# A change to a kernel

A Trainium2 kernel in raw Bass. Each change is traced through the code before it is run; then its result is given, and at the end why.

## The reference

~~~python
import numpy as np
import jax
import jax.numpy as jnp
def _softmax(x, axis=-1):
    return jax.nn.softmax(x, axis=axis)
def _gelu(x):
    return jax.nn.gelu(x, approximate=True)
def _silu(x):
    return jax.nn.silu(x)
def _sigmoid(x):
    return jax.nn.sigmoid(x)
def _layernorm(x, axis=-1, eps=1e-05):
    m = jnp.mean(x, axis=axis, keepdims=True)
    v = jnp.var(x, axis=axis, keepdims=True)
    return (x - m) / jnp.sqrt(v + eps)
def _scatter_add(tgt, idx, src, axis=0):
    return tgt.at[idx].add(src)
def _segment_sum(src, seg, n):
    return jax.ops.segment_sum(src, seg, n)
kernel_name = 'mk_macaron_d1_jaxref_r8_ffa20f'
def setup_inputs(seed: int=0):
    np.random.seed(seed)
    _w = jnp.asarray
    def _L0_attn_setup():
        import jax, jax.numpy as jnp
        import numpy as np
        B, S, E, H = (2, 256, 128, 16)
        D = E // H
        key = jax.random.key(seed)
        ks = jax.random.split(key, 8)
        hidden_states = jax.random.normal(ks[0], (B, S, E), dtype=jnp.float32)
        Wq = jax.random.normal(ks[1], (E, E), dtype=jnp.float32) * 0.02
        Wk = jax.random.normal(ks[2], (E, E), dtype=jnp.float32) * 0.02
        Wv = jax.random.normal(ks[3], (E, E), dtype=jnp.float32) * 0.02
        bq = jnp.zeros((E,), jnp.float32)
        bk = jnp.zeros((E,), jnp.float32)
        bv = jnp.zeros((E,), jnp.float32)
        eye = jnp.eye(E, dtype=jnp.float32)
        Wfq = eye + jax.random.normal(ks[4], (E, E), dtype=jnp.float32) * 0.02
        Wfk = eye + jax.random.normal(ks[5], (E, E), dtype=jnp.float32) * 0.02
        bfq = jnp.zeros((E,), jnp.float32)
        bfk = jnp.zeros((E,), jnp.float32)
        return dict(hidden_states=hidden_states, Wq=Wq, bq=bq, Wk=Wk, bk=bk, Wv=Wv, bv=bv, Wfq=Wfq, bfq=bfq, Wfk=Wfk, bfk=bfk)
    _L0_attn_in = _L0_attn_setup()
    def _L0_ffn_setup():
        import jax, jax.numpy as jnp
        import numpy as np
        E = 32
        K = 4
        H = 128
        F = 128
        LIMIT = 7.0
        ALPHA = 1.702
        EPS = 1e-05
        def _rmsnorm(x, scale):
            t = x * jax.lax.rsqrt(jnp.mean(x * x, axis=-1, keepdims=True) + EPS)
            return t * scale
        def _swiglu(h):
            glu = jnp.minimum(h[..., ::2], LIMIT)
            lin = jnp.clip(h[..., 1::2], -LIMIT, LIMIT)
            return glu * jax.nn.sigmoid(ALPHA * glu) * (lin + 1.0)
        key = jax.random.key(seed)
        ks = jax.random.split(key, 8)
        B, S = (1, 128)
        x = jax.random.normal(ks[0], (B, S, H), dtype=jnp.float32)
        norm_scale = jnp.ones((H,), dtype=jnp.float32)
        gate_w = jax.random.normal(ks[1], (E, H), dtype=jnp.float32) * 0.02
        gate_b = jnp.zeros((E,), dtype=jnp.float32)
        w1 = jax.random.normal(ks[2], (E, 2 * F, H), dtype=jnp.float32) * 0.02
        b1 = jnp.zeros((E, 2 * F), dtype=jnp.float32)
        w2 = jax.random.normal(ks[3], (E, H, F), dtype=jnp.float32) * 0.02
        b2 = jnp.zeros((E, H), dtype=jnp.float32)
        return {'x': x, 'norm_scale': norm_scale, 'gate_w': gate_w, 'gate_b': gate_b, 'w1': w1, 'b1': b1, 'w2': w2, 'b2': b2}
    _L0_ffn_in = _L0_ffn_setup()
    _d = {'L0_attn_hidden_states': _L0_attn_in['hidden_states'], 'L0_attn_Wq': _L0_attn_in['Wq'], 'L0_attn_bq': _L0_attn_in['bq'], 'L0_attn_Wk': _L0_attn_in['Wk'], 'L0_attn_bk': _L0_attn_in['bk'], 'L0_attn_Wv': _L0_attn_in['Wv'], 'L0_attn_bv': _L0_attn_in['bv'], 'L0_attn_Wfq': _L0_attn_in['Wfq'], 'L0_attn_bfq': _L0_attn_in['bfq'], 'L0_attn_Wfk': _L0_attn_in['Wfk'], 'L0_attn_bfk': _L0_attn_in['bfk'], 'L0_ffn_norm_scale': _L0_ffn_in['norm_scale'], 'L0_ffn_gate_w': _L0_ffn_in['gate_w'], 'L0_ffn_gate_b': _L0_ffn_in['gate_b'], 'L0_ffn_w1': _L0_ffn_in['w1'], 'L0_ffn_b1': _L0_ffn_in['b1'], 'L0_ffn_w2': _L0_ffn_in['w2'], 'L0_ffn_b2': _L0_ffn_in['b2']}
    _x0 = _d['L0_attn_hidden_states']
    _d['L0_attn_hidden_states'] = jax.random.normal(jax.random.fold_in(jax.random.key(seed), 1), (16, 256, 128), dtype=_x0.dtype)
    del _x0
    return _d
def reference(L0_attn_hidden_states, L0_attn_Wq, L0_attn_bq, L0_attn_Wk, L0_attn_bk, L0_attn_Wv, L0_attn_bv, L0_attn_Wfq, L0_attn_bfq, L0_attn_Wfk, L0_attn_bfk, L0_ffn_norm_scale, L0_ffn_gate_w, L0_ffn_gate_b, L0_ffn_w1, L0_ffn_b1, L0_ffn_w2, L0_ffn_b2):
    def _L0_attn_ref(hidden_states, Wq, bq, Wk, bk, Wv, bv, Wfq, bfq, Wfk, bfk):
        import jax, jax.numpy as jnp
        import numpy as np
        B, S, E, H = (2, 256, 128, 16)
        D = E // H
        b, s, e = hidden_states.shape
        d = e // H
        q = jax.nn.softmax((hidden_states @ Wq.T + bq) @ Wfq.T + bfq, axis=-1)
        k = jax.nn.softmax((hidden_states @ Wk.T + bk) @ Wfk.T + bfk, axis=-1)
        v = hidden_states @ Wv.T + bv
        split = lambda t: t.reshape(b, s, H, d).transpose(0, 2, 1, 3)
        q, k, v = (split(q), split(k), split(v))
        scores = jnp.einsum('bhsd,bhtd->bhst', q, k)
        probs = scores / jnp.sum(scores, axis=-1, keepdims=True)
        ctx = jnp.einsum('bhst,bhtd->bhsd', probs, v)
        return ctx.transpose(0, 2, 1, 3).reshape(b, s, e)
    def _L0_ffn_ref(x, norm_scale, gate_w, gate_b, w1, b1, w2, b2):
        import jax, jax.numpy as jnp
        import numpy as np
        E = 32
        K = 4
        H = 128
        F = 128
        LIMIT = 7.0
        ALPHA = 1.702
        EPS = 1e-05
        def _rmsnorm(x, scale):
            t = x * jax.lax.rsqrt(jnp.mean(x * x, axis=-1, keepdims=True) + EPS)
            return t * scale
        def _swiglu(h):
            glu = jnp.minimum(h[..., ::2], LIMIT)
            lin = jnp.clip(h[..., 1::2], -LIMIT, LIMIT)
            return glu * jax.nn.sigmoid(ALPHA * glu) * (lin + 1.0)
        B, S, _ = x.shape
        t = _rmsnorm(x, norm_scale)
        g = t @ gate_w.T + gate_b
        tf = t.reshape(-1, H)
        gf = g.reshape(-1, E)
        T = tf.shape[0]
        vals, idx = jax.lax.top_k(gf, K)
        w = jax.nn.softmax(vals, axis=-1)
        combine = jnp.zeros((T, E), dtype=tf.dtype).at[jnp.arange(T)[:, None], idx].add(w)
        h1 = jnp.einsum('th,efh->tef', tf, w1) + b1
        h = _swiglu(h1)
        hw = h * combine[:, :, None]
        out = jnp.einsum('tef,ehf->th', hw, w2) + combine @ b2
        return x + out.reshape(B, S, H)
    x = L0_attn_hidden_states
    x = x + 0.5 * _L0_ffn_ref(_layernorm(x, axis=-1), L0_ffn_norm_scale, L0_ffn_gate_w, L0_ffn_gate_b, L0_ffn_w1, L0_ffn_b1, L0_ffn_w2, L0_ffn_b2)
    x = x + _L0_attn_ref(_layernorm(x, axis=-1), L0_attn_Wq, L0_attn_bq, L0_attn_Wk, L0_attn_bk, L0_attn_Wv, L0_attn_bv, L0_attn_Wfq, L0_attn_bfq, L0_attn_Wfk, L0_attn_bfk)
    x = x + 0.5 * _L0_ffn_ref(_layernorm(x, axis=-1), L0_ffn_norm_scale, L0_ffn_gate_w, L0_ffn_gate_b, L0_ffn_w1, L0_ffn_b1, L0_ffn_w2, L0_ffn_b2)
    return x
_drawn_inputs = setup_inputs
def setup_inputs(seed=0):
    import zlib
    import numpy as np
    out = dict(_drawn_inputs(seed))
    spreads = {'L0_attn_bq': (0.0, 0.1),
     'L0_attn_bk': (0.0, 0.1),
     'L0_attn_bv': (0.0, 0.1),
     'L0_attn_bfq': (0.0, 0.1),
     'L0_attn_bfk': (0.0, 0.1),
     'L0_ffn_norm_scale': (1.0, 0.2),
     'L0_ffn_gate_b': (0.0, 0.1),
     'L0_ffn_b1': (0.0, 0.1),
     'L0_ffn_b2': (0.0, 0.1)}
    factors = {}
    for name, (base, spread) in spreads.items():
        noise = np.random.default_rng([zlib.crc32(name.encode()), seed]).standard_normal(out[name].shape)
        drawn = base * np.exp(spread * noise) if base else spread * noise
        out[name] = jnp.asarray(drawn.astype(out[name].dtype))
    for name, factor in factors.items():
        out[name] = (out[name] * factor).astype(out[name].dtype)
    return out
~~~

## The kernel

This version passes the check below. Parts that the changes do not touch are left out, as marked.

~~~python
from contextlib import ExitStack
import concourse.bass as bass
from concourse import mybir
P = 128
H = 128
NTOK = 4096
NTILE = NTOK // P
NCHUNK = 2
CT = NTILE // NCHUNK
NE = 32
TOPK = 4
PAIRS = CT * TOPK
GT = 4
EW = 3 * H
ST = -(-(CT * TOPK + NE - 1) // (2 * GT)) * 2 * GT
NG = ST // GT
GW = GT * H
SLOTS = ST * P
# ... lines 19 to 24 left out
NRG = CT // GT
# ... lines 26 to 28 left out
NGF = NCHUNK * NG
# ... lines 30 to 35 left out
STORE_LAG = 6
# ... lines 37 to 39 left out
ACT = mybir.ActivationFunctionType
F32 = mybir.dt.float32
# ... lines 42 to 47 stand in the diff
        body(k, k % 2, k // 2)
    for first, stop, run in ((lead, cut or n, body), (cut or n, n, late)):
# ... lines 50 to 58 left out
def wait_count(eng, sem, count):
    if not isinstance(count, int) or count > 0:
        eng.wait_ge(sem, count)
def build(nc, x, wq, bq, wk, bk, wvT, bv, wfqT, bfq, wfkT, bfk,
          nscale, gwT, gate_b, w12T, b1, b2, out, xs, ys):
    with ExitStack() as ctx:
        def sb(name, shape, dt=F32):
            return ctx.enter_context(nc.sbuf_tensor(name, shape, dt))
# ... lines 67 to 76 stand in the diff
        swish = sb("swish", [P, 2, GW])
        hid = sb("hid", [P, 2, GW])
        hidT = sb("hidT", [P, 2, GW])
        yrow = sb("yrow", [P, 2, GW])
# ... lines 81 to 83 left out
        before = sb("before", [P, P], BF16)
        ones = sb("ones", [P, P], BF16)
# ... lines 86 to 95 left out
        gb_f = sb("gb_f", [96, NE])
# ... lines 97 to 103 stand in the diff
        wq_s = sb("wq_s", [P, H])
        wk_s = sb("wk_s", [P, H])
        wfq_s = sb("wfq_s", [P, H])
        wfk_s = sb("wfk_s", [P, H])
# ... lines 108 to 114 stand in the diff
        dif = sb("dif", [P, CT])
        var = sb("var", [P, CT])
        vq = sb("vq", [P, 2 * CT])
        rs = sb("rs", [P, 2 * CT])
        nshift = sb("nshift", [P, CT])
# ... lines 120 to 138 left out
        pos_a = sb("pos_a", [P, PAIRS], I32)
        pos_b = sb("pos_b", [P, PAIRS], I32)
        row = sb("row", [P, NCHUNK * PAIRS], I32)
        dlog = sb("dlog", [P, PAIRS])
        elog = sb("elog", [P, PAIRS])
# ... lines 144 to 150 stand in the diff
        ssum = sb("ssum", [P, 2, 4])
        vext = sb("vext", [P, 2, 2, H + 2])
        qT = hidT[:, 1].rearrange("p (s n) -> p s n", s=2)
        kvd = sb("kvd", [P, 2, KVW])
        weightsT = [[glulin[:, 0].rearrange("p s n -> p (s n)"), glulin[:, 1].rearrange("p s n -> p (s n)")],
                    [xT[:].rearrange("p s n -> p (s n)"), hidT[:].rearrange("p s n -> p (s n)")]]
        drec = sb("drec", [P, 2, NHEAD])
# ... lines 158 to 165 stand in the diff
        SPAN = PS[0:NE, 4, 2:3]
        BASE = PS[:, 4, 4:4 + NE]
        EID = PS[0:1, 4, 64:64 + ST]
        EXPERT = PS[:, 7, 384:384 + NE]
        WTOP = [PS[:, 5, 256 + c * PAIRS:256 + (c + 1) * PAIRS] for c in range(NCHUNK)]
        KV = PS[:, 6, 0:H + 2]
        CTX = PS[:, 7, 0:2 * KVW].rearrange("p (a n) -> p a n", a=2)
        x_loaded = [sem(f"x_loaded{g}") for g in range(NRG)]
# ... lines 174 to 189 left out
        u_done = sem("u_done")
        u2_done = sem("u2_done")
# ... lines 192 to 196 left out
        b2_done = sem("b2_done")
        b2_added = sem("b2_added")
        uT_done = sem("uT_done")
# ... lines 200 to 214 left out
        scattered = [sem(f"scattered{c}") for c in range(NCHUNK)]
        xrow_loaded = [sem(f"xrow_loaded{r}") for r in range(2)]
# ... lines 217 to 223 stand in the diff
        swish_ready = sem("swish_ready")
        hid_ready = sem("hid_ready")
        hidT_ready = sem("hidT_ready")
        yrow_ready = sem("yrow_ready")
# ... lines 228 to 251 left out
        based = sem("based")
# ... lines 253 to 259 stand in the diff
        ZW = PAIRS // 2 * H
# ... lines 261 to 268 left out
        def _(sp):
# ... lines 270 to 273 left out
            sp.dma_start(scale_col[:], nscale).then_inc(router_loaded, 16)
# ... lines 275 to 281 left out
            for c in range(NCHUNK):
# ... lines 283 to 286 left out
                if c == 0:
# ... lines 288 to 290 left out
                    sp.dma_start(W[:], w12T).then_inc(w_loaded, 16)
                    for dst, src in ((wq_s, wq), (wk_s, wk), (wfq_s, wfqT), (wfk_s, wfkT)):
                        sp.dma_start(dst[:], src).then_inc(attn_loaded, 16)
                    sp.dma_start(qkvW[:, 2 * H:3 * H], wvT).then_inc(attn_loaded, 16)
                    sp.dma_start(bqk_s[:, 0:1], bq).then_inc(attn_loaded, 16)
                    sp.dma_start(bqk_s[:, 1:2], bk).then_inc(attn_loaded, 16)
                    for n, src in enumerate((bfq, bfk, bv)):
                        sp.dma_start(abias_f[:, n * H:(n + 1) * H], src.partition_broadcast(96)).then_inc(attn_loaded, 16)
                    sp.wait_ge(bias_ready, 2)
                    for q in range(3):
                        sp.dma_start(b1_3[q:q + 1, :].rearrange("o (e n) -> o e n", n=2 * H),
# ... lines 302 to 310 stand in the diff
                    sp.dma_start(ys_v[c][bass.ds(k, 1)].rearrange("g p n -> (g p) n"), yrow[:, r, :])\
                        .then_inc(yrow_stored[r], 16)
                lead = STORE_LAG + 2
                held = {1: (NG - 5, NG - 4), 2: (NG - 3,), 3: (NG - 2,), 4: (NG - 1,)}
                for c in range(NCHUNK):
                    if c:
                        store(c - 1, NG - STORE_LAG, (NG - STORE_LAG) % 2)
                    sp.wait_ge(scattered[c], 16 * PAIRS * (f + 1))
                    for k in range(lead):
                        load(c, k, k % 2)
                        if k >= STORE_LAG:
                            store(c, k - STORE_LAG, (k - STORE_LAG) % 2)
                        for n in held.get(k, ()) if c else ():
                            store(c - 1, n, n % 2)
# ... lines 325 to 332 left out
            for c in range(NCHUNK):
                for g in range(NCG):
                    sp.wait_ge(b2_added, NCHUNK + c + 1)
# ... lines 336 to 345 left out
        def _(pool):
            made = [0]
            def step(ins):
                made[0] += 1
                ins.then_inc(const_step, 1)
# ... lines 351 to 385 left out
            for q in range(NRG):
# ... lines 387 to 391 left out
                with nc.allow_low_precision(reason="sums of at most one 1, then of at most four"):
# ... lines 393 to 396 left out
                    if q < NRG - 1:
# ... lines 398 to 400 left out
                        pool.wait_ge(halves_ready, q + 1)
# ... lines 402 to 416 stand in the diff
                if 20 <= i < 32 and (i - 20) % 3 == 0:
                    pool.wait_ge(mask_ready, NRG + (i - 20) // 3 + 1)
                elif i == 31:
# ... lines 420 to 428 left out
                elif i == 58:
                    pool.wait_ge(b2_done, 1)
                elif i == 61:
                    pool.wait_ge(b2_added, 1)
            def keep_to_attention(c, i):
                ph = NCHUNK + c
                k, part = divmod((i - 9 - 2 * c) * 355 // 100, 10)
# ... lines 436 to 439 left out
                elif i == 47 or i == 49:
                    pool.wait_ge(logits_done, ph * NRG + (i - 45) // 2)
                elif 53 <= i < 53 + 2 * NRG and i % 2:
                    pool.wait_ge(mask_ready, ph * NRG + (i - 51) // 2)
                elif i == 61:
                    pool.wait_ge(counted, ph + 1)
            def keep_to_b2(i):
                if i == 16:
                    pool.wait_ge(b2_copied, 4 * NCHUNK)
                elif i == 20 or i == 24:
# ... lines 450 to 461 stand in the diff
                        pool.wait_ge(rows_ready, GT)
                    for k in range(TOPK):
                        if c:
                            keep_to_experts(ph // NCHUNK, 0, t * TOPK + k)
                        elif ph:
                            keep_to_attention(1, t * TOPK + k)
                        else:
                            keep_to_front(t * TOPK + k)
# ... lines 470 to 476 stand in the diff
                for r in range(2):
                    pool.wait_ge(yrow_stored[r], 16 * (NG // 2) * (ph + 1))
# ... lines 479 to 481 left out
                for t in range(CT):
                    if ph and t % CG == 0:
                        pool.wait_ge(combined, PAIRS * (ph - 1) + TOPK * (t + CG))
# ... lines 485 to 504 left out
        def _(act):
# ... lines 506 to 509 left out
            def route(ph, n):
# ... lines 511 to 522 stand in the diff
                    act.wait_ge(router_loaded, 16 * NROUTER)
                for q in range(NRG):
                    Q = ph * NRG + q
                    act.wait_ge(uT_done, Q + 1)
                    wait_count(act, logits_done, Q - 1)
# ... lines 528 to 533 stand in the diff
                    if t in SCALAR_TILES:
                        act.wait_ge(u_done, CT // 2 * ph + SCALAR_TILES.index(t) + 1)
                    else:
                        act.wait_ge(u2_done, CT // 2 * ph + VECTOR_TILES.index(t) + 1)
                    a.activation(xt, xt, ACT.Identity, scale=bscale[:, t:t + 1], bias=bshift[:, t:t + 1])\
                        .then_inc(base_done, 1)
# ... lines 540 to 617 stand in the diff
                    for j in range(4):
                        step(i * 4 + (8 + j), j % 2, i * 2 + (8 + j) // 2)
                seam()
                for k in range(NG + 3, NG + 8):
# ... lines 622 to 626 left out
            def attention(c, n):
# ... lines 628 to 636 left out
                def step(k, r, m):
                    s = 1 - r
                    if live(k, -1, NB):
                        norm_rows(k + 1, s)
                    if live(k, 0, NB):
                        act.wait_ge(qkv_turned, k + (a0 + 1))
                        a.activation(aT[:, r, :], PS[:, 0, 0:2 * H], ACT.Copy).then_inc(aT_ready, 1)
                    if live(k, 2, NB):
                        act.wait_ge(qkv_turned, k + (a0 + 1))
                        wait_count(act, ctx_kv_done, k + (b0 - 2))
                        a.activation(qT[:, r, :], PS[:, 1, 0:2 * H], ACT.Copy).then_inc(qT_ready, 1)
                    if live(k, 1, NB):
                        act.wait_ge(nmax_ready, k + n0)
                        wait_count(act, ctx_kv_done, k + (b0 - 2))
                        for i in range(4):
                            a.activation(esm[:, s, i, :], PS[:, 2 + 2 * s + i // 2, (i % 2) * H:(i % 2 + 1) * H], ACT.Exp,
                                         bias=nmax[:, s, i:i + 1], accum_out=ssum[:, s, i:i + 1]).then_inc(esm_ready, 1)
                    if c == 0 and live(k, 1, NB):
                        act.wait_ge(srec_ready, k + n0)
                        for i in range(2):
                            a.activation(vext[:, s, i, 0:H], PS[:, 2 + 2 * s + i, 2 * H:3 * H], ACT.Copy,
                                         scale=vext[:, s, i, H:H + 1]).then_inc(v_copied, 1)
# ... lines 659 to 662 left out
            def shifted_w1(k, r, m):
                act.wait_ge(shift_done, k + 1)
                a.activation(w1_pair(k), TP[r].rearrange("p (e n) -> p e n", e=2), ACT.Copy).then_inc(w_ready, 1)
            sweep(act, 0, NE // 2, 0, shifted_w1)
            def add_b2(f):
                for c in range(NCHUNK):
                    act.wait_ge(b2_turned, f * NCHUNK + c + 1)
                    for i in range(2):
                        a.activation(weightsT[c][i], PS[:, 2 * i:2 * i + 2, :].rearrange("p b n -> p (b n)"), ACT.Copy)\
                            .then_inc(b2_copied, 1)
            add_b2(0)
            experts(0)
            for c in range(NCHUNK):
                attention(c, NCHUNK + 2 * c)
                route(NCHUNK + c, NCHUNK + 2 * c + 1)
# ... lines 678 to 680 left out
        def _(dve):
# ... lines 682 to 687 left out
            def stats(t, c):
                v.bn_stats(st[:, bass.ds(t * 6, 6)], X[:, bass.ds(t * H, H)]).then_inc(stats_done[c], 1)
# ... lines 690 to 705 left out
            def route(ph, n, between=None):
                c = ph % NCHUNK
                normalise(c, 1 if ph < NCHUNK else 3, n, slice(CT, 2 * CT))
# ... lines 709 to 719 stand in the diff
                if ph == 0:
# ... lines 721 to 724 left out
                for q in range(NRG):
                    Q = ph * NRG + q
                    tiles = range(q * GT, (q + 1) * GT)
                    dve.wait_ge(logits_done, Q + 1)
# ... lines 729 to 838 left out
            class Combine:
                def __init__(self, t, r, m, c, f):
                    self.t, self.r, self.m, self.c, self.f, self.ph = t, r, m, c, f, f * NCHUNK + c
                def add(self, j):
# ... lines 843 to 848 left out
                    v.scalar_tensor_tensor(xt, YG[:, bass.ds(t * TOPK + j, 1), :].rearrange("p o h -> p (o h)"),
                                           wtop[:, bass.ds(t * TOPK + (self.c * PAIRS + j), 1)], xt,
                                           ALU.mult, ALU.add).then_inc(combined, 1)
                def stats(self):
# ... lines 853 to 859 stand in the diff
                    def add(j):
                        if adding:
                            adding.add(j)
                    add(0)
                    if live(k, 1, NGF):
                        dve.wait_ge(multiplied, k + m0)
                        wait_count(dve, swish_ready, k + (g0 - 2))
                        v.tensor_scalar(glu[:, s, :].rearrange("p (q f) -> p q f", q=GT), h1[:, 0],
                                        LIMIT, None, ALU.min).then_inc(glu_ready, 1)
                    add(1)
                    if live(k, 1, NGF):
                        wait_count(dve, hid_ready, k + (g0 - 2))
                        v.tensor_scalar(lin[:, s, :].rearrange("p (q f) -> p q f", q=GT), h1[:, 1],
                                        -LIMIT, LIMIT, ALU.max, ALU.min).then_inc(lin_ready, 1)
                    add(2)
                    if live(k, 1, NGF):
# ... lines 876 to 882 stand in the diff
                    if adding and f == 0:
                        adding.stats()
# ... lines 885 to 895 left out
                for k in range(COMB_A + 2 * CTA, NGF + 1):
                    step(k, k % 2)
# ... lines 898 to 903 stand in the diff
                if ph == NPHASE - 1:
                    pairs[-1:] = [(stop - 2,), (stop - 1,)]
                for tiles in pairs:
                    t0, n = tiles[0], len(tiles)
# ... lines 908 to 910 left out
                    if t0 > first:
                        dve.wait_ge(combined, PAIRS * ph + TOPK * (t0 - 2))
                    for k in range(TOPK):
                        for t in tiles:
                            if k:
                                dve.wait_ge(combined, PAIRS * ph + TOPK * t0 + n * (k - 1) + t - t0 + 1)
# ... lines 917 to 919 left out
                            part = PS[:, bank, t % GT * H:(t % GT + 1) * H]
# ... lines 921 to 1050 left out
        def _(pe):
            te = nc.tensor
            def turn(dst, src, n):
                for q in range(n):
                    last = te.transpose(dst[:, q * P:(q + 1) * P], src[:, q * H:(q + 1) * H], ident[:])
                return last
            def route(ph):
                c = ph % NCHUNK
                def turned(q):
# ... lines 1060 to 1067 stand in the diff
                    for i in range(GT):
                        te.matmul(LOG[q % 2][:, i * NE:(i + 1) * NE], tT[:, q % 2, i * P:(i + 1) * P], gw[:],
# ... lines 1070 to 1075 left out
                def rank(q):
                    pe.wait_ge(mask_ready, ph * NRG + q + 1)
# ... lines 1078 to 1081 left out
                    if q == NRG - 1:
                        for i in range(GT):
                            last = te.matmul(CNT, own[i], ones[:, 0:1], start=False, stop=(i == GT - 1))
# ... lines 1085 to 1113 left out
                te.matmul(EID, ones[0:NE, 0:1], ended[:], start=True, stop=True).then_inc(eid_done, 1)
            def experts(f):
                g0 = f * NGF
                def experts_of(g):
                    _, es = nc.values_load_multi_w_load_instructions(
# ... lines 1119 to 1132 stand in the diff
                    wait_count(pe, glu_ready, n + (g0 - 1))
                    wait_count(pe, lin_ready, n + (g0 - 1))
                    for q in range(GT):
                        h1 = H1[r][:, q * 2 * H:(q + 1) * 2 * H]
# ... lines 1137 to 1196 stand in the diff
                def step(k, r, m):
                    s = 1 - r
                    if live(k, 1, NB):
                        pe.wait_ge(aT_ready, k + n0)
                        wait_count(pe, v_copied, (k + (n0 - 2)) * 2)
                        for i in range(2):
                            o = PS[:, 2 + 2 * s + i, 0:3 * H]
                            te.matmul(o, parts_on[:], abias_p[:], start=True, stop=False)
                            te.matmul(o, aT[:, s, i * P:(i + 1) * P], qkvW[:], start=False, stop=True)
                    if live(k, 0, NB):
                        pe.wait_ge(arow_ready, (k + (n0 + 1)) * 2)
                        wait_count(pe, aT_ready, k + n0)
                        last = turn(PS[:, 0, :], arow[:, r, :], 2)
                        if not live(k, 2, NB):
                            last.then_inc(qkv_turned, 1)
                    if live(k, 2, NB):
                        pe.wait_ge(esm_ready, (k + (n0 - 1)) * 4)
                        wait_count(pe, qT_ready, k + (n0 - 2))
                        for i in range(2):
                            last = te.transpose(PS[:, 1, i * P:(i + 1) * P], esm[:, r, 2 * i, :], ident[:])
                        last.then_inc(qkv_turned, 1)
                    if live(k, 3, NB):
                        pe.wait_ge(kvd_ready, (k + (n0 - 2)) * 2)
                        pe.wait_ge(qT_ready, k + (n0 - 2))
                        wait_count(pe, attn_done, k + (n0 - 3))
                        for i in range(2):
                            last = te.matmul(CTX[:, i, :], qT[:, s, i * P:(i + 1) * P], kvd[:, s, :],
                                             start=True, stop=True)
                        if not live(k, 2, NB):
                            last.then_inc(ctx_kv_done, 1)
                    if live(k, 2, NB):
                        pe.wait_ge(v_copied, (k + (n0 - 1)) * 2)
                        wait_count(pe, kvd_ready, (k + (n0 - 2)) * 2)
                        for i in range(2):
                            last = te.matmul(KV, esm[:, r, 2 * i + 1, :], vext[:, r, i, :], start=(i == 0), stop=(i == 1))
                        last.then_inc(ctx_kv_done, 1)
# ... lines 1233 to 1277 left out
            for f in range(2):
                pe.wait_ge(route_done, (f + 1) * NCHUNK)
                pe.wait_ge(rows_ready, CT * (f + 1) * NCHUNK)
# ... lines 1281 to 1287 stand in the diff
                    pe.wait_ge(bias_ready, 3)
# ... lines 1289 to 1323 left out
    xs = [nc.dram_tensor(f"xs{c}", (SLOTS, H), F32, kind="Internal").ap() for c in range(NCHUNK)]
# ... lines 1325 to 1328 left out
~~~

## The check

Each version is built for the chip and then run in the instruction-level simulator with its race detector on. The run must end, and the outputs must be finite and agree with the reference within bounds. A version can fail by a data race, a semaphore race, a deadlock, NaN or inf, wrong values, a read of memory that it has not written, or a refusal by the build. The simulator fills memory that was never written with NaN and refuses most reads of bytes that still belong to an earlier tile. The race detector takes semaphore waits and drains, with what follows from them, as order. Queue order serves between TensorE's matmuls and transposes, except in the row-tile case below; on another engine it does not order a compute instruction's write after an earlier compute instruction's read, whatever the distance. It also counts as data races, when nothing orders them, two engines on one PSUM bank and 32-partition quadrant, reads included; two matmuls from different row tiles of one tiling mode into one bank and quadrant; and two Pool instructions in which different Q7 cores both read or both write the same 16 partitions, the cores being counted from each operand's start partition. A wait on an engine's compute instruction covers its earlier compute instructions. Most reads of SBUF or PSUM bytes last written under another tensor's name are refused, padding included.

## Change 1, to the kernel above

~~~diff
--- before.py
+++ after.py
@@ -42,6 +42,7 @@
 BF16 = mybir.dt.bfloat16
 I32 = mybir.dt.int32
 U32 = mybir.dt.uint32
+U16 = mybir.dt.uint16
 X_AXIS = mybir.AxisListType.X
 def sweep(eng, lead, n, tail, body, cut=None, late=None, steps=2):
     for k in range(lead):
@@ -67,10 +68,11 @@
         def sem(name):
             return ctx.enter_context(nc.semaphore(name))
         X = sb("X", [P, NTILE * H])
-        U = sb("U", [P, NTILE * H])
+        U = sb("U", [P, CT * H])
+        planes = sb("planes", [P, NTILE * H])
         W = sb("W", [P, NE * EW])
         YG = sb("YG", [P, PAIRS, H])
-        xrow = sb("xrow", [P, 2, GW])
+        xP = sb("xP", [P, 2, 2 * GW], U16)
         xT = sb("xT", [P, 2, GW])
         glulin = sb("glulin", [P, 2, 2, GW])
         glu, lin = glulin[:, 0], glulin[:, 1]
@@ -97,7 +99,7 @@
         gb_r = sb("gb_r", [96, NE])
         gb_p = sb("gb_p", [96, NE], BF16)
         b1_f = sb("b1_f", [96, 2 * H])
-        b1_r = sb("b1_r", [96, 2 * H])
+        b1_r = swish[0:96, 0, 0:2 * H]
         b1_p = sb("b1_p", [96, 2 * H], BF16)
         b1_3 = sb("b1_3", [3, NE * 2 * H], BF16)
         b2_s = sb("b2_s", [P, H])
@@ -108,7 +110,7 @@
         bqk_s = sb("bqk_s", [P, 2])
         qkvW = sb("qkvW", [P, 3 * H])
         abias_f = sb("abias_f", [96, 3 * H])
-        abias_r = sb("abias_r", [96, 3 * H])
+        abias_r = swish[0:96, 1, 0:3 * H]
         abias_p = sb("abias_p", [96, 3 * H], BF16)
         st = sb("st", [P, NTILE * 6])
         sum2 = sb("sum2", [P, CT])
@@ -144,7 +146,7 @@
         esum = sb("esum", [P, CT])
         erec = sb("erec", [P, CT])
         wtop = sb("wtop", [P, NCHUNK * PAIRS])
-        arow = sb("arow", [P, 2, 2 * H])
+        arow = glu
         aT = hidT[:, 0].rearrange("p (s n) -> p s n", s=2)
         nmax = sb("nmax", [P, 2, 4])
         esm = swish[:].rearrange("p s (a h) -> p s a h", a=4)
@@ -158,8 +160,8 @@
         PS = ctx.enter_context(nc.psum_tensor("PS", [P, 8, 512], F32))
         TP = [PS[:, 0, :], PS[:, 1, :]]
         H1 = [PS[:, 2:4, :].rearrange("p a n -> p (a n)"), PS[:, 4:6, :].rearrange("p a n -> p (a n)")]
-        HT = PS[:, 6, :]
-        YP = PS[:, 7, :]
+        HT = [PS[:, 0, :], PS[:, 6, :]]
+        YP = [PS[:, 7, :], PS[:, 1, :]]
         LOG = [PS[:, 2, 0:GT * NE], PS[:, 5, 0:GT * NE]]
         RANK = PS[:, 3, :]
         CNT = PS[0:NE, 4, 0:1]
@@ -217,7 +219,8 @@
         turned = sem("turned")
         xT_ready = sem("xT_ready")
         multiplied = sem("multiplied")
-        seam_turned = sem("seam_turned")
+        lifted = sem("lifted")
+        planes_ready = sem("planes_ready")
         seam_multiplied = sem("seam_multiplied")
         glu_ready = sem("glu_ready")
         lin_ready = sem("lin_ready")
@@ -253,7 +256,7 @@
         out_stored = sem("out_stored")
         x_v = x.rearrange("(c t p) h -> c p t h", c=NCHUNK, p=P)
         out_v = out.rearrange("(g t p) h -> g p t h", t=CG, p=P)
-        xs_v = [a.rearrange("(g p q) h -> g p (q h)", p=P, q=GT) for a in xs]
+        xs_v = [a.bitcast(U16).rearrange("(g r) n -> g r n", r=GW) for a in xs]
         ys_v = [a.rearrange("(g p q) h -> g p (q h)", p=P, q=GT) for a in ys]
         ZN = 8 * H
         zero = YG[:, 0:8, :].rearrange("p (o a) h -> p o (a h)", o=1)
@@ -302,9 +305,9 @@
                                      b1_p[NE * q:NE * q + NE, :]).then_inc(b1_spread, 16)
             def experts(f):
                 def load(c, k, r):
-                    t0 = f * (NGF + 3) + c * NG
-                    wait_count(sp, turned, k + (t0 - 4 if c == 0 and isinstance(k, int) and k < 2 else t0 - 1))
-                    sp.dma_start(xrow[:, r, :], xs_v[c][bass.ds(k, 1)].rearrange("g p n -> (g p) n"))\
+                    wait_count(sp, xT_ready, k + (f * NGF + c * NG - 1))
+                    sp.dma_start_transpose(xP[:, r, :].rearrange("p (w n) -> p w n", w=2),
+                                           xs_v[c][bass.ds(k, 1)].rearrange("g r n -> (g r) n"))\
                         .then_inc(xrow_loaded[r], 16)
                 def store(c, k, r):
                     sp.wait_ge(yrow_ready, k + (f * NGF + c * NG + 1))
@@ -402,15 +405,17 @@
                         g.tensor_tensor(tsum[:, q * NE:(q + 1) * NE], halves[:, 0:NE], halves[:, NE:2 * NE], ALU.add)\
                             .then_inc(tsum_ready, 1)
             def keep_to_experts(f, c, i):
-                k, part = divmod((36 * i + (2750 if c else -100)) // 10, 10)
+                k, part = divmod((36 * i + (2380 if c else -100)) // 10, 10)
                 if k < 1:
                     return
                 if part >= 7 and k < NGF:
                     pool.wait_ge(xT_ready, f * NGF + k + 1)
                 elif part >= 5 and k >= 3:
                     pool.wait_ge(hidT_ready, f * NGF + k - 2)
+                elif part >= 2 and k >= 3:
+                    pool.wait_ge(turned, f * NGF + k - 2)
                 elif part >= 2:
-                    pool.wait_ge(turned, f * (NGF + 3) + k + 1)
+                    pool.wait_ge(xT_ready, f * NGF + k)
                 elif k > 1:
                     pool.wait_ge(multiplied, f * (NGF + 4) + k - 1)
             def keep_to_front(i):
@@ -450,12 +455,12 @@
                     pool.wait_ge(b2_done, NCHUNK + (i - 16) // 4)
             def scatter(ph):
                 c = ph % NCHUNK
-                pool.wait_ge(u_done, CT // 2 * (ph + 1))
-                pool.wait_ge(u2_done, CT // 2 * (ph + 1))
                 pool.wait_ge(rows_ready, CT * ph + (GT if ph else 1))
                 if ph < NCHUNK:
                     pool.wait_ge(filled[c], 16 * NZ)
                 for t in range(CT):
+                    if t % GT == 0:
+                        pool.wait_ge(planes_ready, NRG * ph + t // GT + 1)
                     if t and t % GT == 0:
                         pool.wait_ge(rows_ready, CT * ph + t + GT)
                     elif ph == 0 and t == 1:
@@ -470,7 +475,7 @@
                         i = c * PAIRS + t * TOPK + k
                         pool.indirect_dma_start(
                             out=xs[c], out_offset=bass.IndirectOffsetOnAxis(ap=row[:, i:i + 1], axis=0),
-                            in_=U[:, (c * CT + t) * H:(c * CT + t + 1) * H], in_offset=None,
+                            in_=planes[:, (c * CT + t) * H:(c * CT + t + 1) * H], in_offset=None,
                         ).then_inc(scattered[c], 16)
             def gather(ph):
                 c = ph % NCHUNK
@@ -511,12 +516,12 @@
                 c = ph % NCHUNK
                 normalise(n)
                 act.wait_ge(norm_ready, n + 1)
-                if ph >= NCHUNK:
-                    act.wait_ge(scattered[c], 16 * PAIRS * (ph // NCHUNK))
+                wait_count(act, uT_done, NRG * ph)
+                wait_count(act, planes_ready, NRG * ph)
                 def rows(first, stop):
                     for t in SCALAR_TILES[first:stop]:
                         i = (c * CT + t) * H
-                        a.activation(U[:, i:i + H], X[:, i:i + H], ACT.Identity, scale=rs[:, CT + t:CT + t + 1],
+                        a.activation(U[:, t * H:(t + 1) * H], X[:, i:i + H], ACT.Identity, scale=rs[:, CT + t:CT + t + 1],
                                      bias=nshift[:, t:t + 1]).then_inc(u_done, 1)
                 rows(0, GT)
                 if ph == 0:
@@ -528,6 +533,18 @@
                     a.activation(tT[:, q % 2, :], TP[q % 2], ACT.Copy, scale=scale_col[:, 0:1]).then_inc(tT_done, 1)
                     if q == 0:
                         rows(GT, CT // 2)
+                if ph >= NCHUNK:
+                    act.wait_ge(scattered[c], 16 * PAIRS * (ph // NCHUNK))
+                for q in range(NRG):
+                    Q, i = ph * NRG + q, (c * CT + q * GT) * H
+                    act.wait_ge(u_done, CT // 2 * ph + (q + 1) * (GT // 2))
+                    act.wait_ge(u2_done, CT // 2 * ph + (q + 1) * (GT // 2))
+                    wait_count(act, planes_ready, Q - 1)
+                    a.activation(hid[:, q % 2, :], U[:, q * GW:(q + 1) * GW], ACT.Copy, bias=1.0).then_inc(lifted, 1)
+                    act.wait_ge(lifted, Q + 1)
+                    a.activation(planes[:, i:i + GW].bitcast(U16).rearrange("p (t w h) -> p t w h", w=2, h=H),
+                                 hid[:, q % 2, :].bitcast(U16).rearrange("p (t h w) -> p t w h", w=2, h=H), ACT.Copy)\
+                        .then_inc(planes_ready, 1)
                 act.wait_ge(res_ready, ph + 1)
                 for t in range(CT):
                     xt = X[:, (c * CT + t) * H:(c * CT + t + 1) * H]
@@ -540,78 +557,72 @@
                 act.wait_ge(dlog_ready, ph + 1)
                 a.activation(elog[:], dlog[:], ACT.Exp).then_inc(elog_ready, 1)
             def experts(f):
-                g0, t0, m0 = f * NGF, f * (NGF + 3), f * (NGF + 4)
-                def copy_y(n, r, m, bank):
+                g0, m0 = f * NGF, f * (NGF + 4)
+                def copy_y(n, r, m):
                     wait_count(act, yrow_stored[r], (m + (g0 // 2)) * 16)
-                    a.activation(yrow[:, r, :], bank, ACT.Copy).then_inc(yrow_ready, 1)
+                    a.activation(yrow[:, r, :], YP[r], ACT.Copy).then_inc(yrow_ready, 1)
                 def swish_of(n, r):
                     act.wait_ge(glu_ready, n + (g0 + 1))
                     wait_count(act, hid_ready, n + (g0 - 1))
                     a.activation(swish[:, r, :], glu[:, r, :], ACT.Gelu_apprx_sigmoid).then_inc(swish_ready, 1)
                 def copy_hid(n, r):
-                    a.activation(hidT[:, r, :], HT, ACT.Copy).then_inc(hidT_ready, 1)
-                def copy_rows(n, r):
-                    act.wait_ge(turned, n + (t0 + 1))
+                    act.wait_ge(turned, n + (g0 + 1))
+                    a.activation(hidT[:, r, :], HT[r], ACT.Copy).then_inc(hidT_ready, 1)
+                def join_rows(n, r, m):
+                    act.wait_ge(xrow_loaded[r], (m + (g0 // 2 + 1)) * 16)
                     wait_count(act, multiplied, n + (m0 - 1))
-                    a.activation(xT[:, r, :], TP[r], ACT.Copy, bias=1.0).then_inc(xT_ready, 1)
+                    a.activation(xT[:, r, :].bitcast(U16).rearrange("p (q n w) -> p q n w", q=GT, w=2),
+                                 xP[:, r, :].rearrange("p (w n q) -> p q n w", q=GT, w=2), ACT.Copy).then_inc(xT_ready, 1)
                 def step(k, r, m):
                     s = 1 - r
                     if live(k, 5, NGF) and not (isinstance(k, int) and NG + 3 <= k <= NG + 4):
                         act.wait_ge(multiplied, k + (m0 - 1))
-                        copy_y(k - 5, s, m - (3 if r == 0 else 2), YP)
+                        copy_y(k - 5, s, m - (3 if r == 0 else 2))
                     if live(k, 2, NGF):
                         swish_of(k - 2, r)
                     if live(k, 3, NGF):
-                        act.wait_ge(turned, k + (t0 + 1))
                         wait_count(act, multiplied, k + (m0 - 1))
                         copy_hid(k - 3, s)
-                    copy_rows(k, r)
+                    join_rows(k, r, m)
                 def seam():
                     k, m = NG, NG // 2
-                    z, y = 3 * f, 4 * f
+                    y = 4 * f
                     act.wait_ge(multiplied, k + (m0 - 1))
-                    copy_y(k - 5, 1, m - 3, YP)
+                    copy_y(k - 5, 1, m - 3)
                     swish_of(k - 2, 0)
-                    act.wait_ge(seam_turned, z + 1)
-                    act.wait_ge(multiplied, k + (m0 - 1))
                     copy_hid(k - 3, 1)
                     act.wait_ge(seam_multiplied, y + 1)
-                    copy_y(k - 4, 0, m - 2, YP)
+                    copy_y(k - 4, 0, m - 2)
                     swish_of(k - 1, 1)
+                    copy_hid(k - 2, 0)
                     act.wait_ge(seam_multiplied, y + 2)
-                    copy_y(k - 3, 1, m - 2, YP)
-                    act.wait_ge(seam_turned, z + 2)
-                    copy_hid(k - 2, 0)
-                    copy_rows(k, 0)
-                    copy_rows(k + 1, 1)
+                    copy_y(k - 3, 1, m - 2)
+                    copy_hid(k - 1, 1)
                     act.wait_ge(seam_multiplied, y + 3)
-                    copy_y(k - 2, 0, m - 1, YP)
-                    act.wait_ge(seam_turned, z + 3)
-                    copy_hid(k - 1, 1)
+                    copy_y(k - 2, 0, m - 1)
                     act.wait_ge(seam_multiplied, y + 4)
-                    copy_y(k - 1, 1, m - 1, YP)
+                    copy_y(k - 1, 1, m - 1)
+                    join_rows(k, 0, m)
+                    join_rows(k + 1, 1, m)
                     swish_of(k, 0)
-                    copy_rows(k + 2, 0)
+                    join_rows(k + 2, 0, m + 1)
                 def end():
                     n, m = NGF, NGF // 2
                     act.wait_ge(multiplied, n + (m0 - 1))
-                    copy_y(n - 5, 1, m - 3, YP)
+                    copy_y(n - 5, 1, m - 3)
                     swish_of(n - 2, 0)
-                    act.wait_ge(turned, n + (t0 + 1))
                     copy_hid(n - 3, 1)
                     swish_of(n - 1, 1)
                     act.wait_ge(multiplied, n + (m0 + 1))
-                    copy_y(n - 4, 0, m - 2, YP)
-                    act.wait_ge(turned, n + (t0 + 2))
+                    copy_y(n - 4, 0, m - 2)
                     copy_hid(n - 2, 0)
                     act.wait_ge(multiplied, n + (m0 + 2))
-                    copy_y(n - 3, 1, m - 2, TP[1])
-                    act.wait_ge(turned, n + (t0 + 3))
+                    copy_y(n - 3, 1, m - 2)
                     copy_hid(n - 1, 1)
                     act.wait_ge(multiplied, n + (m0 + 3))
-                    copy_y(n - 2, 0, m - 1, YP)
+                    copy_y(n - 2, 0, m - 1)
                     act.wait_ge(multiplied, n + (m0 + 4))
-                    copy_y(n - 1, 1, m - 1, H1[0][:, 0:GW])
+                    copy_y(n - 1, 1, m - 1)
                 for k in range(8):
                     step(k, k % 2, k // 2)
                 with act.Fori(0, (NG - 8) // 4) as i:
@@ -709,11 +720,11 @@
                 link(v.tensor_scalar(bscale[:], rs[:, 0:CT], 0.5, 1.0, ALU.mult, ALU.add))
                 v.scalar_tensor_tensor(bshift[:], sum2[:], -0.25, rs[:, 0:CT], ALU.mult, ALU.mult).then_inc(res_ready, 1)
                 dve.wait_ge(norm_ready, n + 1)
-                if ph >= NCHUNK:
-                    dve.wait_ge(scattered[c], 16 * PAIRS * (ph // NCHUNK))
+                wait_count(dve, uT_done, NRG * ph)
+                wait_count(dve, planes_ready, NRG * ph)
                 for t in VECTOR_TILES:
                     i = (c * CT + t) * H
-                    v.tensor_scalar(U[:, i:i + H], X[:, i:i + H], rs[:, CT + t:CT + t + 1], nshift[:, t:t + 1],
+                    v.tensor_scalar(U[:, t * H:(t + 1) * H], X[:, i:i + H], rs[:, CT + t:CT + t + 1], nshift[:, t:t + 1],
                                     ALU.mult, ALU.add).then_inc(u2_done, 1)
                 if between:
                     between()
@@ -853,7 +864,7 @@
                     dve.wait_ge(combined, self.t * TOPK + (PAIRS * self.ph + TOPK))
                     stats(self.t + self.c * CT, self.c)
             def experts(f):
-                g0, t0, m0 = f * NGF, f * (NGF + 3), f * (NGF + 4)
+                g0, m0 = f * NGF, f * (NGF + 4)
                 def step(k, r, adding=None):
                     s = 1 - r
                     h1 = H1[s].rearrange("p (q g f) -> p g q f", q=GT, g=2)
@@ -876,7 +887,7 @@
                         dve.wait_ge(swish_ready, k + g0)
                         dve.wait_ge(lin_ready, k + g0)
                         if live(k, 3, NGF):
-                            dve.wait_ge(turned, k + (t0 + 1))
+                            dve.wait_ge(turned, k + (g0 - 2))
                         v.scalar_tensor_tensor(hid[:, s, :], lin[:, s, :], 1.0, swish[:, s, :], ALU.add, ALU.mult)\
                             .then_inc(hid_ready, 1)
                     add(3)
@@ -898,6 +909,8 @@
             def combine(ph, first, stop):
                 c = ph % NCHUNK
                 bank = 6 if c else 0
+                if c == 0:
+                    dve.wait_ge(hidT_ready, (ph // NCHUNK + 1) * NGF - 1)
                 if ph != NCHUNK:
                     dve.wait_ge(b2_added, ph // NCHUNK * NCHUNK + NCHUNK)
                 pairs = [(t0, t0 + 1) for t0 in range(first, stop, 2)]
@@ -1060,8 +1073,7 @@
                     pe.wait_ge(u_done, CT // 2 * ph + (q + 1) * (GT // 2))
                     pe.wait_ge(u2_done, CT // 2 * ph + (q + 1) * (GT // 2))
                     wait_count(pe, tT_done, ph * NRG + q - 1)
-                    t0 = (c * CT + q * GT) * H
-                    turn(TP[q % 2], U[:, t0:t0 + GW], GT).then_inc(uT_done, 1)
+                    turn(TP[q % 2], U[:, q * GW:(q + 1) * GW], GT).then_inc(uT_done, 1)
                 def scores(q):
                     pe.wait_ge(tT_done, ph * NRG + q + 1)
                     wait_count(pe, topi_done, (ph * NRG + q - 1) * GT)
@@ -1119,14 +1131,10 @@
                         eid[0:1, bass.ds(g * GT, GT)], engines=[te.engine], min_val=0, max_val=(NE - 1) * EW,
                         skip_runtime_bounds_check_because="the router cuts them to NE - 1 times EW")
                     return es
-                def turn_rows(n, r, m):
-                    pe.wait_ge(xrow_loaded[r], (m + (g0 // 2 + 1)) * 16)
-                    wait_count(pe, xT_ready, n + (g0 - 1))
-                    return turn(TP[r], xrow[:, r, :], GT)
                 def turn_hid(n, r):
                     pe.wait_ge(hid_ready, n + (g0 + 1))
-                    wait_count(pe, hidT_ready, n + g0)
-                    return turn(HT, hid[:, r, :], GT)
+                    wait_count(pe, hidT_ready, n + (g0 - 1))
+                    turn(HT[r], hid[:, r, :], GT).then_inc(turned, 1)
                 def first_product(n, r):
                     es = experts_of(n)
                     pe.wait_ge(xT_ready, n + (g0 + 1))
@@ -1137,60 +1145,55 @@
                         last = te.matmul(h1, xT[:, r, q * P:(q + 1) * P], W[:, bass.ds(es[q], 2 * H)],
                                          start=True, stop=True)
                     return last
-                def second_product(n, r, bank, copied):
+                def second_product(n, r):
                     es = experts_of(n)
                     pe.wait_ge(hidT_ready, n + (g0 + 1))
-                    wait_count(pe, yrow_ready, copied + g0)
+                    wait_count(pe, yrow_ready, n + (g0 - 1))
                     for q in range(GT):
-                        last = te.matmul(bank[:, q * H:(q + 1) * H], hidT[:, r, q * P:(q + 1) * P],
+                        last = te.matmul(YP[r][:, q * H:(q + 1) * H], hidT[:, r, q * P:(q + 1) * P],
                                          W[:, bass.ds(es[q] + 2 * H, H)], start=True, stop=True)
                     return last
-                def step(k, r, m):
-                    last = turn_rows(k, r, m)
+                def step(k, r):
                     if live(k, 3, NGF):
-                        last = turn_hid(k - 3, 1 - r)
-                    last.then_inc(turned, 1)
+                        turn_hid(k - 3, 1 - r)
                     if live(k, 1, NGF):
                         last = first_product(k - 1, 1 - r)
                         if live(k, 4, NGF) and not (isinstance(k, int) and k == NG + 3):
-                            last = second_product(k - 4, r, YP, k - 4)
+                            last = second_product(k - 4, r)
                         last.then_inc(multiplied, 1)
                 def seam():
                     k = NG
-                    turn_hid(k - 3, 1).then_inc(seam_turned, 1)
+                    turn_hid(k - 3, 1)
                     first_product(k - 1, 1).then_inc(multiplied, 1)
-                    second_product(k - 4, 0, YP, k - 4).then_inc(seam_multiplied, 1)
-                    turn_rows(k, 0, k // 2).then_inc(turned, 1)
-                    second_product(k - 3, 1, YP, k - 3).then_inc(seam_multiplied, 1)
-                    turn_hid(k - 2, 0).then_inc(seam_turned, 1)
-                    turn_rows(k + 1, 1, k // 2).then_inc(turned, 1)
-                    second_product(k - 2, 0, YP, k - 2).then_inc(seam_multiplied, 1)
-                    turn_hid(k - 1, 1).then_inc(seam_turned, 1)
+                    second_product(k - 4, 0).then_inc(seam_multiplied, 1)
+                    turn_hid(k - 2, 0)
+                    second_product(k - 3, 1).then_inc(seam_multiplied, 1)
+                    turn_hid(k - 1, 1)
+                    second_product(k - 2, 0).then_inc(seam_multiplied, 1)
+                    second_product(k - 1, 1).then_inc(seam_multiplied, 1)
                     first_product(k, 0).then_inc(multiplied, 1)
-                    second_product(k - 1, 1, YP, k - 1).then_inc(seam_multiplied, 1)
-                    turn_rows(k + 2, 0, k // 2 + 1).then_inc(turned, 1)
                     first_product(k + 1, 1).then_inc(multiplied, 1)
                 def end():
                     n = NGF
-                    turn_hid(n - 3, 1).then_inc(turned, 1)
+                    turn_hid(n - 3, 1)
                     first_product(n - 1, 1).then_inc(multiplied, 1)
-                    second_product(n - 4, 0, YP, n - 4).then_inc(multiplied, 1)
-                    turn_hid(n - 2, 0).then_inc(turned, 1)
-                    second_product(n - 3, 1, TP[1], n - 4).then_inc(multiplied, 1)
-                    turn_hid(n - 1, 1).then_inc(turned, 1)
-                    second_product(n - 2, 0, YP, n - 3).then_inc(multiplied, 1)
-                    second_product(n - 1, 1, H1[0][:, 0:GW], n - 3).then_inc(multiplied, 1)
+                    second_product(n - 4, 0).then_inc(multiplied, 1)
+                    turn_hid(n - 2, 0)
+                    second_product(n - 3, 1).then_inc(multiplied, 1)
+                    turn_hid(n - 1, 1)
+                    second_product(n - 2, 0).then_inc(multiplied, 1)
+                    second_product(n - 1, 1).then_inc(multiplied, 1)
                 for k in range(8):
-                    step(k, k % 2, k // 2)
+                    step(k, k % 2)
                 with pe.Fori(0, (NG - 8) // 8) as i:
                     for j in range(8):
-                        step(i * 8 + (8 + j), j % 2, i * 4 + (8 + j) // 2)
+                        step(i * 8 + (8 + j), j % 2)
                 seam()
                 for k in range(NG + 3, NG + 8):
-                    step(k, k % 2, k // 2)
+                    step(k, k % 2)
                 with pe.Fori(0, (NGF - NG - 8) // 8) as i:
                     for j in range(8):
-                        step(i * 8 + (NG + 8 + j), j % 2, i * 4 + (NG + 8 + j) // 2)
+                        step(i * 8 + (NG + 8 + j), j % 2)
                 end()
             def attention(c):
                 n0 = c * NB
@@ -1281,7 +1284,7 @@
                 if f == 0:
                     pe.wait_ge(b2_added, NCHUNK)
                 for i in range(NIDLE_E[f]):
-                    te.matmul(YP, ones[:], ones[:, 0:1].broadcast_to([P, GW]), start=True, stop=True)
+                    te.matmul(YP[0], ones[:], ones[:, 0:1].broadcast_to([P, GW]), start=True, stop=True)
                 experts(f)
                 pe.wait_ge(yrow_ready, (f + 1) * NGF)
                 if f == 0:
~~~

### Trace

1. Hunks in order.
 - Adds dtype `U16`.
 - `U` shrinks to CT*H, `planes` is new at NTILE*H, and `xrow` becomes u16 `xP`.
 - `b1_r` and `abias_r` become views of `swish`; `arow` becomes `glu`.
 - `HT` becomes banks 0 and 6, `YP` banks 7 and 1.
 - `seam_turned` goes; `lifted` and `planes_ready` come.
 - `xs_v` becomes a u16 view of 512 rows by 256.
 - SP `load`: waits on `xT_ready` instead of `turned`, and issues a DMA transpose into `xP`.
 - Pool: pacing constants change, `scatter` waits `planes_ready`, and its source is `planes`.
 - ACT `route`: new waits, plus lift and split activations through `hid`.
 - ACT `experts`: `join_rows` replaces `copy_rows`; step and end change, and the seam is reordered.
 - DVE: `U` index and waits, the `turned` count before `hid`, and a `hidT_ready` wait in `combine`.
 - PE: row transposes removed, `turned` counts only hid transposes, the seam is reordered, and the idle matmuls target `YP[0]`.

2. Constants. CT = 16, so CT*TOPK = 64 and 64 + 31 = 95. ST = 12*8 = 96, NG = 24, NGF = 48, GW = 512. SLOTS = 96*128 = 24*512, so the new `xs_v` divides exactly. Printed SBUF changes: U -8 KiB, planes +16, xP equal to xrow at 4 KiB, b1_r -1, abias_r -1.5, arow -2, net +3.5 KiB per partition. The total cannot be formed from the printed lines.

3. Layout. The split writes each token row as 128 low halves and then 128 high halves (`t w h` from `t h w`). The transpose gives xP[p, w, n] = half w of element p of row n, with n in 0..511. Row n is n//4 and q = n%4, which is what `"p (w n q) -> p q n w"` reads, and the output `(q n w)` puts low before high. A u16 value passes through fp32 exactly. The feature order and the slot order (p*4+q, as in `ys_v`) match. The bias of 1.0 moves to the lift. In the first pass padding rows now hold 0 instead of 1, and no token gathers them.

4. Transpose legality. The Trainium skill's DMA page requires HWDGE, 2-byte elements, an SBUF destination, a partition count that is a multiple of 16 and 32-byte alignment. SP issues it, the dtype is u16, there are 128 partitions, and slot r starts 2048 bytes apart. The printed transposing DMAs all come from SP, one stream. The scatter carries the halves as F32 rows, and some pairs may spell a NaN pattern. It is a copy of bytes, with no arithmetic under that dtype. Whether the simulator tests such a copy is not settled here, so it stays a small risk.

5. Route buffers. Rewriting `U` in phase ph waits `uT_done` and `planes_ready` at NRG*ph, which covers both readers. `hid[:, q % 2]` is rewritten after `planes_ready` Q-1, covering the split of q-2. The split waits `lifted` Q+1. Scatter tile t waits `planes_ready` NRG*ph + t//GT + 1. Phases 2 and 3 wait `scattered[c]` before overwriting `planes`. DVE's first `hid` write in experts waits `swish_ready`, which covers ACT's earlier reads of hid. These close. The writers and last readers of `b1_r`, `abias_r` and part of `arow` are in omitted lines.

6. PE counts. `turned` now reaches n+1 with `turn_hid(n)`: steps give n = 0..20, the seam 21..23, later steps 24..44, end 45..47. `copy_hid` waits n + g0 + 1, which agrees. DVE at step k writes hid n = k-1 over n = k-3 and waits `turned` k-2, which agrees. HT[r] is reused after `hidT_ready` n-1, and YP[r] after `yrow_ready` n-1; both cover n-2. `multiplied` is k after step k, 24, 25, 26 through the seam, and 52 at the end, matching m0.

7. xP reuse. `load` of overall group n overwrites xP of n-2, whose join is xT_ready count n-1. The wait `k + (f * NGF + c * NG - 1)` is exactly that, so there is no race. But the wait now depends on ACT's seam order. Does anything ahead of the join need a later SP instruction?

8. ACT's seam, f = 0, k = 24, m = 12, has these in order: `copy_y(k - 2, 0, m - 1)`, `copy_y(k - 1, 1, m - 1)`, `join_rows(k, 0, m)`. `copy_y` of group 23 first executes `wait_count(act, yrow_stored[r], (m + (g0 // 2)) * 16)` with r = 1 and m argument 11, so 176. That is eleven odd stores: 1, 3, ..., 21. Group 22 needs eleven even stores, 0..20.

9. SP around the seam. The held table is `{1: (NG - 5, NG - 4), 2: (NG - 3,), 3: (NG - 2,), 4: (NG - 1,)}`, that is 1: (19, 20), 2: (21,), 3: (22,), 4: (23,). With c = 1, SP stores group 18, waits `scattered[1]`, then runs:
 - k = 0: load(1,0), waiting xT_ready 23.
 - k = 1: load(1,1), waiting xT_ready 24, met by the join of group 23 in the last step before the seam. Then stores 19 and 20.
 - k = 2: load(1,2), waiting xT_ready 2 + 24 - 1 = 25. Only afterwards does the held loop store 21.

10. Could store 21 have been issued earlier in the omitted SP loop? With STORE_LAG = 6 the loads of chunk 0 end at k = 23, whose store is 17. The printed `store(c - 1, NG - STORE_LAG, ...)` then does 18 and the held table 19 to 23, each once. So 21 belongs to k = 2 alone. The odd stores before it are 1..19, ten of them, and `yrow_stored[1]` is at most 160.

11. The cycle. xT_ready 25 is incremented only by `join_rows(24)`, since groups 0..23 gave 24. That join stands behind `copy_y(23)` on ACT, which needs `yrow_stored[1]` at 176. The 176 needs store 21 on SP, which stands behind load(1,2), which needs xT_ready 25. Each queue is held at its own wait, so no schedule escapes. Before the change the same load waited `turned` 25, which PE's `turn_rows(k, 0, ...)` gave after `second_product(k - 4, ...)` and needed no store of 21; that is why the held table worked then.

12. Could the run stop earlier in the seam? copy_y(21) needs ten odd stores (through 19, at k = 1) and copy_y(22) needs store 20, also at k = 1. Loads 0 and 1 need only counts 23 and 24. Pool pacing for the chunk 1 scatter reaches (36*63 - 100)//10 = 216, hence k = 21 and part 6: `hidT_ready` 19, already available. PE's seam products through `second_product(23)` wait for yrow_ready up to 22 and hidT_ready up to 24, both given ahead of copy_y(23), so they run. ACT arrives at copy_y(23) and stops there.

13. Remaining places. In `end`, copy_y follows the matching `multiplied` counts 49..52. `combine` for c = 0 waits hidT_ready NGF - 1, the last read of bank 0 as HT[0]. Neither is reached in the first expert pass.

14. Weighing. The cycle of SP's load(1,2), ACT's copy_y(23), store 21 and join_rows(24) is certain on every schedule. The aliases with omitted users, the build's acceptance of the 3-D transpose destination, the unformed space total and the F32 view of the halves are only possible faults ahead of it. The forecast is a hang in the seam of the first expert pass.

Verdict before the run: it deadlocks (chance of passing: 4 in 100).

### Result

The version produced NaN or inf.

~~~text
NonfiniteError: planes has 34 nan elements, 0.20751953125%
~~~

## Trying a fix

Step 4 raised this fault: 34 NaN at 0.2075...% means 16384 elements, one [128, 128] F32 scatter source; of its 8192 words of paired low halves, about one in 256 looks NaN. Both scatter ends need integer types. The hidden cycle of step 11 needs store 21 before load(1,2).

~~~diff
--- before.py
+++ after.py
@@ -70,5 +70,5 @@
         X = sb("X", [P, NTILE * H])
         U = sb("U", [P, CT * H])
-        planes = sb("planes", [P, NTILE * H])
+        planes = sb("planes", [P, NTILE * H], I32)
         W = sb("W", [P, NE * EW])
         YG = sb("YG", [P, PAIRS, H])
@@ -315,5 +315,5 @@
                         .then_inc(yrow_stored[r], 16)
                 lead = STORE_LAG + 2
-                held = {1: (NG - 5, NG - 4), 2: (NG - 3,), 3: (NG - 2,), 4: (NG - 1,)}
+                held = {1: (NG - 5, NG - 4, NG - 3), 3: (NG - 2,), 4: (NG - 1,)}
                 for c in range(NCHUNK):
                     if c:
@@ -475,5 +475,5 @@
                         i = c * PAIRS + t * TOPK + k
                         pool.indirect_dma_start(
-                            out=xs[c], out_offset=bass.IndirectOffsetOnAxis(ap=row[:, i:i + 1], axis=0),
+                            out=xs[c].bitcast(I32), out_offset=bass.IndirectOffsetOnAxis(ap=row[:, i:i + 1], axis=0),
                             in_=planes[:, (c * CT + t) * H:(c * CT + t + 1) * H], in_offset=None,
                         ).then_inc(scattered[c], 16)
~~~

Both ends of the scatter become I32 of the same width, so rows and offsets stay and no float test meets the halves. Store 21 needs only copy_y(21), which ACT reaches without load(1,2); then copy_y(23) and join 24 proceed, and stores 22 and 23 still precede copy_y(24) and copy_y(25). Open risks are the bitcast scatter target, the 3-D transpose destination and aliases whose users are left out. A pass is somewhat likelier than not. Chance of passing: 60 in 100.

The patched version failed with a data race.

~~~text
RaceCondition: Single-core race (core 0)
WRITE(xT) without proper synchronization with prior op READ(xT) which is PE instruction #233, but this WRITE is only synchronized with PE instructions through #232.
Prior Instruction I-6304 :  PE Matmult wait:S[b2_copied]>=3 out=[dt.float32@PS_set:[[4096, 128], [1, 128]]] in=[dt.float32@b2_s_set:[[128, 128], [1, 128]], dt.float32@xT_set:[[1024, 128], [1, 128]]] start_tensor_calc=True stop_tensor_calc=True tile_size=(128, 128) tile_position=(0, 0) 
Current Instruction I-2696 : ACT Activation wait:S[xrow_loaded0]>=16 out=[dt.uint16@xT_set:[[2048, 128], [1, 1024]]] in=[dt.uint16@xP_set:[[2048, 128], [1, 4], [4, 128], [512, 2]], 0, 1, 0] func=ActivationFunctionType.Copy  update:S[xT_ready]++1
~~~

### A second try, on top of the first

The NaN of the first try is gone: its I32 cure held, and a race that the NaN hid now shows. Whether its reordering of the stores holds is not yet shown. The READ is a PE matmul of the b2 product, with xT as weights, because weightsT[1][0] is a view of xT. The WRITE is join_rows(0), whose only wait is xrow_loaded0 at 16; `multiplied` is at n + m0 - 1 = -1, so no wait. join_rows(1) has the same gap at count 0. The change removed copy_rows' `turned` wait, which PE answered only after b2_added at NCHUNK. ACT therefore has to wait for that count once, after add_b2(0) and before experts(0). Both xT slots are then covered. In the second pass `multiplied` 51 and 52 cover these b2 reads, and b2_added likely rises only after it.

~~~diff
--- before.py
+++ after.py
@@ -683,4 +683,5 @@
                             .then_inc(b2_copied, 1)
             add_b2(0)
+            act.wait_ge(b2_added, NCHUNK)
             experts(0)
             for c in range(NCHUNK):
~~~

The wait orders both first joins after the b2 products, provided that b2_added follows b2_done in the left-out lines. It should add no cycle: before the change ACT's first copy_rows already hung on PE passing the same count. The risks now lie past this point: the moved store 21, the order of the transposed 3-D destination, and the new glu, swish and PSUM aliases. None has yet been run, so a further hidden fault remains possible. Chance of passing: 66 in 100.

The patched version passed the check.

The pass confirms the two patches together. The wait cures the xT race, and the I32 types only quiet the NaN test, since the scatter moves the same bytes as before; the moved store 21 was in every patched run and was not tested alone, and nothing was run on a chip. Given up is the overlap of the first joins with the b2 additions. Moving store 21 gives up no overlap with load(1,2): that load waits for join_rows(24), which stands behind copy_y(23) and so behind the end of store 21. That the b2 additions follow the last reads of `xT` rests on left-out lines; the run's race detector found nothing against it. "None has yet been run" is false of the first transposed load: join_rows(0) had passed its wait on it.

## Why change 1 failed

The check tests a float source of a DMA for NaN even when the DMA only copies. Before the change the scatter read `U`, ordinary F32 rows; the split halves are bit patterns. With I32 at both ends the bytes and addresses stay, which cures the fault for the check. The Trainium skill's DMA page has memcpy as the default operation and a cast only where dtypes differ or the destination is float32r.

A removed wait can also take away the order of an alias that no other wait covers: `turned` had ordered the b2 reads before `xT`'s first write.

On a chip. Only the checker objects to this; by the code and the pages no harm to the result on a chip follows (not run).

The trace in hindsight. Step 4 reached the cause ("some pairs may spell a NaN pattern") and left it as "a small risk". It was never counted. The check lists "NaN or inf" among the ways to fail, and the message shows that it also looks at a tensor on the way, not only at the outputs. Dozens of NaNs are to be expected in each tile, and the scatter of phase 0 runs before any expert step. Step 14 therefore ranked a later fault first.

The cycle of steps 8 to 11 recounts correctly, but no run showed it: the failing version stopped before it, and the patched version does not have it, since store 21 now precedes load(1,2).

No step followed the removed `act.wait_ge(turned, ...)` ahead of the first `xT` write, although `weightsT[1][0]` is `xT`. The run after the first try showed that race; `act.wait_ge(b2_added, NCHUNK)` in the patched version closes it.

To carry over. When a change stores raw bits, such as split 16-bit halves, in a tensor declared as a float, count how often an element has all exponent bits set and find the first instruction that reads it as a float, even a plain DMA copy. When a wait is removed, also check the aliases of the buffer that it guarded.
